# A change to a kernel

A Trainium2 kernel in raw Bass. Each change is traced through the code before it is run; then its result is given, and at the end why.

## The inputs

From the reference program:

~~~python
kernel_name = 'mk_conv_preact_d4_conv_nchw384_r2_9b6290'
~~~

The reference program's inputs, by name, type and shape:

~~~text
x: float32 [16, 192, 32, 32]
L0_conv_w_large: float32 [192, 1, 13, 13]
L0_conv_w_small: float32 [192, 1, 3, 3]
L0_conv_g_l: float32 [192]
L0_conv_b_l: float32 [192]
L0_conv_m_l: float32 [192]
L0_conv_v_l: float32 [192]
L0_conv_g_s: float32 [192]
L0_conv_b_s: float32 [192]
L0_conv_m_s: float32 [192]
L0_conv_v_s: float32 [192]
L0_conv_g_i: float32 [192]
L0_conv_b_i: float32 [192]
L0_conv_m_i: float32 [192]
L0_conv_v_i: float32 [192]
L1_conv_w_qkv: float32 [576, 192]
L1_conv_b_qkv: float32 [576]
L1_conv_w_proj: float32 [192, 192]
L1_conv_b_proj: float32 [192]
L1_conv_bias_table: float32 [49, 6]
L2_conv_W_proj: float32 [416, 192]
L2_conv_b_proj: float32 [416]
L2_conv_A_log: float32 [192, 16]
L2_conv_D: float32 [192]
L2_conv_dt_bias: float32 [192]
L2_conv_W_out: float32 [192, 192]
L2_conv_b_out: float32 [192]
L3_conv_W_proj: float32 [416, 192]
L3_conv_b_proj: float32 [416]
L3_conv_A_log: float32 [192, 16]
L3_conv_D: float32 [192]
L3_conv_dt_bias: float32 [192]
L3_conv_W_out: float32 [192, 192]
L3_conv_b_out: float32 [192]
~~~

## The kernel

This version passes the check below. Parts that the changes do not touch are left out, as marked.

~~~python
import numpy as np
from contextlib import ExitStack
import concourse.bass as bass
from concourse import mybir
F32 = mybir.dt.float32
BF16 = mybir.dt.bfloat16
ALU = mybir.AluOpType
ACT = mybir.ActivationFunctionType
AX = mybir.AxisListType
TAPS, STRIP, STRIPS, IMAGES = 13, 4, 8, 16
ROWS_PER_WINDOW, WINDOWS = 4, 4
J = 16
STEP, QUAD, QUADS = 12, 4, 3
GROUP_CH = 6
# ... lines 15 to 20 stand in the diff
        self.first = isinstance(it, int) and it == 0 and s == 0
    def count(self, per_step, more):
        return self.it * (2 * per_step) + (self.s * per_step + more)
    def channel(self, more):
        return self.it * (2 * STEP) + (self.s * STEP + more)
def conv_layer(nc, tag, x_src, x_dst, w, consts):
    ctx = ExitStack()
    with ctx:
        sb = lambda name, shape, dt=F32: ctx.enter_context(nc.sbuf_tensor(f"{tag}_{name}", shape, dt))
        ps = lambda name, shape: ctx.enter_context(nc.psum_tensor(f"{tag}_{name}", shape, F32))
        sem = lambda name: ctx.enter_context(nc.semaphore(f"{tag}_{name}"))
        PIX = STRIP * 32
        TAP_ROWS = ROWS_PER_WINDOW * TAPS
        COLS = (STRIPS + 3) * IMAGES
        KERNEL = 192 * J
        x = sb("x", [128, 192, PIX])
        toeplitz = [sb(f"toeplitz{i}", [128, STEP, 32, J]) for i in range(2)]
        xn = sb("xn", [128, 2, STEP, PIX])
        strips_t = [sb(f"strips_t{i}", [128, QUAD, COLS]) for i in range(2)]
        w_hi_mid = sb("w_hi_mid", [KT, 192, J], BF16)
        w_low = sb("w_low", [KT, 192, J], BF16)
        select = sb("select", [KT, 32, 128], BF16)
        shift_all = sb("shift_all", [128, 192])
        ident = sb("ident", [128, 128])
        strip_avg = sb("strip_avg", [128, 128])
        stats = sb("stats", [128, 4, 2, 6])
        moments = sb("moments", [128, 4, 2])
        g_mom = sb("g_mom", [128, 4, 2])
        var_eps = sb("var_eps", [128, 4])
        rstd = sb("rstd", [128, 4])
        shift = sb("shift", [128, 4])
# ... lines 52 to 69 stand in the diff
        norm_step, averaged, rstd_made, xn_made = sem("norm_step"), sem("averaged"), sem("rstd_made"), sem("xn_made")
        shifted = sem("shifted")
        stats_seen = sem("stats_seen")
        transposed, strips_made = sem("transposed"), sem("strips_made")
        t_filled, t_drained = sem("t_filled"), sem("t_drained")
        conv_done, added = sem("conv_done"), sem("added")
        PAIRS_OF_STEPS = STEPS // 2
        src = x_src.rearrange("b c h w -> b c (h w)")
        dst = x_dst.rearrange("b c h w -> b c (h w)")
        N_CONSTS = 13
        def schedule(eng, step):
            for s in range(2):
                step(Step(0, s))
            with eng.Fori(1, PAIRS_OF_STEPS - 1) as it:
                for s in range(2):
# ... lines 85 to 90 stand in the diff
            return not is_step(k, STEPS - 1)
        def has_next_pair(k):
            return not (isinstance(k.it, int) and k.it == PAIRS_OF_STEPS - 1)
        def channels(k, first, n):
            c0 = k.channel(first)
            return slice(c0, c0 + n) if isinstance(c0, int) else bass.ds(c0, n)
# ... lines 97 to 108 stand in the diff
                def load(first_pair):
                    for strip in range(STRIPS):
                        c0 = first_pair * (2 * STEP)
                        sl = slice(c0, c0 + 2 * STEP) if isinstance(c0, int) else bass.ds(c0, 2 * STEP)
                        sp.dma_start(x[IMAGES * strip:IMAGES * (strip + 1), sl, :],
                                     src[:, sl, PIX * strip:PIX * (strip + 1)]).then_inc(x_loaded, 16)
                def store(pair):
                    sp.wait_ge(added, pair * (2 * QUADS) + 2 * QUADS)
                    c0 = pair * (2 * STEP)
                    sl = slice(c0, c0 + 2 * STEP) if isinstance(c0, int) else bass.ds(c0, 2 * STEP)
                    for strip in range(STRIPS):
                        sp.dma_start(dst[:, sl, PIX * strip:PIX * (strip + 1)],
                                     x[IMAGES * strip:IMAGES * (strip + 1), sl, :]).then_inc(stored, 16)
                sp.wait_ge(power_made, 2)
# ... lines 123 to 130 stand in the diff
                    store(pair)
                sp.wait_ge(stored, 16 * STRIPS * PAIRS_OF_STEPS)
            @block.tensor
            def _(pe):
                def average(pair):
                    pe.wait_ge(norm_step, pair * 8 + 4)
                    nc.tensor.matmul(out_ps[:, 1, 0:8], strip_avg[:, :], moments[:].rearrange("p a b -> p (a b)"),
                                     start=True, stop=True).then_inc(averaged, 1)
                def transposes(k, q):
                    half, quad = (k.s, q) if q < QUADS else (1 - k.s, 0)
                    slot = (QUADS * k.s + q) % 2
                    if quad == 0:
                        pe.wait_ge(xn_made, k.count(1, 1 if q == 0 else 2))
                    if not (isinstance(k.it, int) and k.it == 0 and QUADS * k.s + q < 2):
                        pe.wait_ge(strips_made, k.count(QUADS, q - 1))
                    for i in range(QUAD):
                        last = nc.tensor.transpose(tr_ps[:, slot, PIX * i:PIX * (i + 1)],
                                                   xn[:, half, QUAD * quad + i, :], ident[:, :])
                    last.then_inc(transposed, 1)
                def build(k, fills):
                    for i in fills:
                        unit = i % 2
                        if k is None:
                            if i >= 2:
                                pe.wait_ge(t_drained, i - 1)
                            cs = slice(0, STEP)
                        else:
                            pe.wait_ge(t_drained, k.count(T_FILLS, T_FILLS + i - 1))
                            cs = channels(k, STEP, STEP)
                        for xi in range(X_PER_FILL):
                            for part, t in enumerate((w_hi_mid, w_low)):
                                last = nc.tensor.matmul(t_ps[:, unit, xi, 0:192],
                                                        select[:, X_PER_FILL * i + xi, :], t[:, cs, :],
                                                        start=(part == 0), stop=(part == 1))
                        last.then_inc(t_filled, 1)
                def convolve(k, q):
                    slot = (QUADS * k.s + q) % 2
                    if q == 0:
                        pe.wait_ge(t_drained, k.count(T_FILLS, T_FILLS))
                    pe.wait_ge(strips_made, k.count(QUADS, q + 1))
                    if not (isinstance(k.it, int) and k.it == 0 and QUADS * k.s + q < 2):
                        pe.wait_ge(added, k.count(QUADS, q - 1))
                    for i in range(QUAD):
                        for o in range(WINDOWS):
                            first = 4 * (WINDOWS - 1 - o)
                            last = nc.tensor.matmul(out_ps[:, slot, PIX * i:PIX * (i + 1)],
                                                    strips_t[slot][:, i, IMAGES * o:IMAGES * o + 128],
                                                    toeplitz[k.s][:, QUAD * q + i, :, first:first + 4],
# ... lines 179 to 184 stand in the diff
                        if has_next(k):
                            build(k, range(3 * q, min(3 * q + 3, T_FILLS)))
                        if k.s == 0 and q == 1 and has_next_pair(k):
                            if not k.first:
                                pe.wait_ge(added, k.count(QUADS, 0))
                            average(k.it + 1)
                            pe.wait_ge(norm_step, k.it * 8 + 13)
                        convolve(k, q)
                pe.wait_ge(consts_loaded, 16 * N_CONSTS)
                average(0)
                pe.wait_ge(weights_made, 1)
                build(None, range(T_FILLS))
                transposes(Step(0, 0), 0)
                schedule(pe, step)
            @block.scalar
            def _(act):
                def evacuate(k, i):
                    buf = 0 if k is None else 1 - k.s
                    act.wait_ge(t_filled, i + 1 if k is None else k.count(T_FILLS, T_FILLS + i + 1))
                    if k is not None and i == 0 and not k.first:
                        act.wait_ge(conv_done, k.count(QUADS, 0))
                    nc.scalar.activation(
                        toeplitz[buf][:, :, X_PER_FILL * i:X_PER_FILL * (i + 1), :].rearrange("p c x j -> p x c j"),
                        t_ps[:, i % 2, :, 0:192].rearrange("p x (c j) -> p x c j", j=J),
# ... lines 209 to 216 left out
            @block.vector
            def _(dve):
                def norm_stats(pair, cs):
                    dve.wait_ge(x_loaded, pair * (16 * STRIPS) + 16 * STRIPS)
                    for g in range(4):
                        for half in range(2):
                            last = nc.vector.bn_stats(stats[:, g, half, :],
                                                      x[:, cs(GROUP_CH * g + 3 * half, 3), :].rearrange("p c x -> p (c x)"))
                    last.then_inc(norm_step, 1)
                    dve.wait_ge(norm_step, pair * 8 + 1)
                    dve.sem_inc(stats_seen, 1)
                    for g in range(4):
                        last = nc.vector.bn_aggr(moments[:, g, :], stats[:, g, :, :].rearrange("p a b -> p (a b)"))
                    last.then_inc(norm_step, 1)
                    dve.wait_ge(norm_step, pair * 8 + 2)
                    nc.vector.tensor_tensor(g_mom[:, :, 0], moments[:, :, 0], moments[:, :, 0], ALU.mult).then_inc(norm_step, 1)
                    dve.wait_ge(norm_step, pair * 8 + 3)
                    nc.vector.tensor_tensor(moments[:, :, 1], moments[:, :, 1], g_mom[:, :, 0], ALU.add).then_inc(norm_step, 1)
                def norm_finish(pair):
                    dve.wait_ge(averaged, pair + 1)
                    nc.vector.tensor_copy(g_mom[:].rearrange("p a b -> p (a b)"), out_ps[:, 1, 0:8]).then_inc(norm_step, 1)
                    dve.wait_ge(norm_step, pair * 8 + 5)
                    nc.vector.tensor_tensor(var_eps[:, :], g_mom[:, :, 0], g_mom[:, :, 0], ALU.mult).then_inc(norm_step, 1)
                    dve.wait_ge(norm_step, pair * 8 + 6)
                    nc.vector.scalar_tensor_tensor(var_eps[:, :], g_mom[:, :, 1], 1e-5, var_eps[:, :],
                                                   ALU.add, ALU.subtract).then_inc(norm_step, 1)
                    dve.wait_ge(rstd_made, pair + 1)
                    nc.vector.scalar_tensor_tensor(shift[:, :], g_mom[:, :, 0], -1.0, rstd[:, :],
                                                   ALU.mult, ALU.mult).then_inc(norm_step, 1)
                    dve.wait_ge(norm_step, pair * 8 + 8)
                def normalise(pair, half, cs):
                    for g in range(2):
                        gg = 2 * half + g
                        last = nc.vector.tensor_scalar(
                            xn[:, half, GROUP_CH * g:GROUP_CH * (g + 1), :].rearrange("p c x -> p (c x)"),
                            x[:, cs(GROUP_CH * gg, GROUP_CH), :].rearrange("p c x -> p (c x)"),
                            rstd[:, gg:gg + 1], shift[:, gg:gg + 1], ALU.mult, ALU.add)
                    last.then_inc(xn_made, 1)
                def strips(k, q):
                    slot = (QUADS * k.s + q) % 2
                    dve.wait_ge(transposed, k.count(QUADS, q + 1))
                    if not (isinstance(k.it, int) and k.it == 0 and QUADS * k.s + q < 2):
                        dve.wait_ge(conv_done, k.count(QUADS, q - 1))
                    t = tr_ps[:, slot, :].rearrange("p (c m) -> p c m", c=QUAD)
                    nc.vector.tensor_copy(strips_t[slot][0:64, :, 2 * IMAGES:2 * IMAGES + 128], t[64:128, :, :])
                    nc.vector.tensor_copy(strips_t[slot][64:128, :, IMAGES:IMAGES + 128], t[0:64, :, :]).then_inc(strips_made, 1)
                def add(k, q):
                    slot = (QUADS * k.s + q) % 2
                    dve.wait_ge(conv_done, k.count(QUADS, q + 1))
# ... lines 266 to 268 left out
                    nc.vector.tensor_tensor(view, out_ps[:, slot, :].rearrange("p (c x y) -> p c y x", c=QUAD, y=STRIP),
                                            view, ALU.add).then_inc(added, 1)
                def in_pair(k, pairs_on):
                    c0 = k.it * (2 * STEP) + 2 * STEP * pairs_on
                    return lambda a, n: slice(c0 + a, c0 + a + n) if isinstance(c0, int) else bass.ds(c0 + a, n)
                def step(k):
                    nxt = in_pair(k, 1)
                    for q in range(QUADS):
                        if q + 1 < QUADS or has_next(k):
                            strips(k, q + 1)
                        if not (k.first and q == 0):
                            add(k, q - 1)
                        if not has_next_pair(k):
                            continue
                        if k.s == 0 and q == 0:
                            norm_stats(k.it + 1, nxt)
                        if k.s == 0 and q == 1:
                            norm_finish(k.it + 1)
                        if k.s == 1 and q == 0:
# ... lines 288 to 340 stand in the diff
                strips(Step(0, 0), 0)
                schedule(dve, step)
                add(Step(PAIRS_OF_STEPS - 1, 1), 2)
            @block.gpsimd
            def _(pool):
                def power(pair):
                    pool.wait_ge(norm_step, pair * 8 + 7)
# ... lines 348 to 353 stand in the diff
                                            ALU.add).then_inc(shifted, 1)
                def step(k):
                    add_shift(k)
                    if k.s == 0 and has_next_pair(k):
                        power(k.it + 1)
                pool.wait_ge(power_made, 1)
                nc.gpsimd.tensor_tensor(variances[:, :], variances[:, :], minus_half[0:96, :], ALU.pow).then_inc(power_made, 1)
                power(0)
                schedule(pool, step)
class Batch:
    def __init__(self, it, s):
        self.it, self.s = it, s
        self.first = isinstance(it, int) and it == 0 and s == 0
    def count(self, per_batch, more):
        return self.it * (2 * per_batch) + (self.s * per_batch + more)
CHUNK = 96
S_STEPS, S_RING, U_RING = 12, 4, 3
S_WINDOWS = 2 * S_STEPS
# ... lines 372 to 386 left out
FIRST_FILLS = ["norm", "de.0", "de.1", "de.2", "bc", "bt", "x.0", "x.1", "dx.0", "x.2", "dx.1", "dx.2"]
MAIN_FILLS = flat(fill_order(False, False))
EARLY = len(MAIN_FILLS) - len(flat(fill_order(True, False)))
class Fill:
    def __init__(self, it, per_pair, offset):
        self.number = it * per_pair + offset
# ... lines 393 to 397 left out
def ssm_layers(nc, x_src, x_dst, w2, w3, consts, images):
# ... lines 399 to 402 left out
    with ctx:
        sb = lambda name, shape, dt=F32: ctx.enter_context(nc.sbuf_tensor(f"{tag}_{name}", shape, dt))
        ps = lambda name, shape: ctx.enter_context(nc.psum_tensor(f"{tag}_{name}", shape, F32))
        sem = lambda name: ctx.enter_context(nc.semaphore(f"{tag}_{name}"))
        C, L, HALF = CHUNK, 1024, 512
# ... lines 408 to 410 left out
        xn = sb("xn", [C + 1, 2, 2, HALF])
# ... lines 412 to 453 left out
        x_loaded = sem("x_loaded")
# ... lines 455 to 497 left out
        def fill(n, name):
# ... lines 499 to 502 left out
            offset = len(FIRST_FILLS) - (0 if host.first else EARLY) + host.s * per
            return Fill(host.it, 2 * per, offset + flat(slots(host)).index(name))
        def ring(kind, i):
            return USES.index((kind, i)) % U_RING
        def await_place(eng, n, kind, i):
            use = USES.index((kind, i)) - U_RING
            if use < 0:
                if not n.first:
                    eng.wait_ge(scanned, n.count(SCANS, 2 * use + 2))
            elif USES[use][0] == "u":
                eng.wait_ge(scanned, n.count(SCANS, 2 * USES[use][1] + 2))
            elif n.first:
                eng.wait_ge(scanned, n.count(SCANS, 2 * USES[use - U_RING][1] + 2))
            else:
                eng.wait_ge(out_taken, before(n).count(3, USES[use][1] + 1))
# ... lines 518 to 520 left out
        def await_fill(eng, f):
            eng.wait_ge(filled, f.number + 1)
        def await_drained(eng, f):
            eng.wait_ge(drained, f.number + 1)
        def schedule(eng, prologue, early, late, tail):
# ... lines 526 to 532 left out
            for layer in range(2):
# ... lines 534 to 538 left out
                if last > first:
                    with eng.Fori(first, last) as it:
# ... lines 541 to 555 left out
        with nc.Block() as block:
            @block.sync
            def _(sp):
                def load(n):
                    sp.dma_start(x[:, :, :], image(sources, n).rearrange("(c p) h w -> p c (h w)", p=C)).then_inc(x_loaded, 16)
# ... lines 561 to 574 left out
                def load_c(n, q):
                    if not n.first:
                        sp.wait_ge(c_applied, n.count(S_STEPS, q - 3))
                    for par in range(2):
                        rows = c_dram[n.s].rearrange("(q i a) t -> q a i t", i=2, a=2)[q, par]
                        sp.dma_start(c_rep[64 * par:64 * par + 64, 2 * q:2 * q + 2, :],
                                     rows[None, :, :].to_broadcast([64, 2, L])).then_inc(c_loaded[q], 16)
                def load_delta(n, db):
                    sp.wait_ge(delta_made, n.count(3, db + 1))
                    if db == 2 and not n.first:
                        sp.sem_inc(delta_seen, 1)
                        sp.wait_ge(decay_made, n.count(TILES_S, 0))
                        sp.sem_inc(rep_free, 1)
# ... lines 588 to 591 left out
                def prologue(n):
                    load(n)
# ... lines 594 to 601 left out
                    sp.dma_start(xn[C:C + 1, :, :, :], consts["ones"]).then_inc(consts_loaded, 16)
                    sp.wait_ge(xn_made, 1)
                    load(after(n))
# ... lines 605 to 618 left out
                def late(n):
# ... lines 620 to 622 left out
                    if not is_last(n) and not is_last(m):
                        sp.wait_ge(xn_made, m.count(1, 1))
                        load(after(m))
# ... lines 626 to 628 left out
                    if not is_last(n):
# ... lines 630 to 632 left out
                        sp.sem_inc(c_store_seen, 1)
                        load_c(m, 0)
                        sp.wait_ge(decay_made, n.count(TILES_S, 16))
                        sp.sem_inc(rep_free, 1)
# ... lines 637 to 642 left out
            @block.tensor
            def _(pe):
                def fill_u(n, w):
# ... lines 646 to 651 left out
                    if not (n.first and w < U_RING):
                        await_place(pe, n, "u", w)
                        pe.sem_inc(window_free, 1)
                    for c in range(8):
                        k, g = divmod(c, 2)
                        for r in (2 * win, 2 * win + 1):
                            rows = slice(32 * r, 32 * r + 32)
                            for par in range(2):
                                at = 256 * g + 64 * k
                                made = nc.tensor.matmul(u_ps[64 * par:64 * par + 64, ring("u", w), r - 2 * win, at:at + 64],
                                                        dx_t[rows, n.s, db, k, 64 * g:64 * g + 64],
                                                        b_diag[rows, npq, c, par, :], start=True, stop=True)
                                if c == 7:
                                    made.then_inc(u_filled, 1)
# ... lines 666 to 682 left out
                def project(n, wt, db):
                    pe.wait_ge(xn_made, n.count(1, 1))
                    for ci in range(2):
                        for g in range(2):
                            last = nc.tensor.matmul(scratch[64 * g:64 * g + 64, :], wt[n.layer][:, ci, 64 * db:64 * db + 64],
                                                    xn[:, ci, g, :], start=(ci == 0), stop=(ci == 1))
                    last.then_inc(filled, 1)
                def project_bc(n):
                    pe.wait_ge(xn_made, n.count(1, 1))
                    for ci in range(2):
                        for i in range(4):
                            which, g = divmod(i, 2)
                            last = nc.tensor.matmul(scratch[32 * i:32 * i + 32, :], w_bc[n.layer][:, ci, 32 * which:32 * which + 32],
                                                    xn[:, ci, g, :], start=(ci == 0), stop=(ci == 1))
                    last.then_inc(filled, 1)
                def turn_b(n):
                    pe.wait_ge(bc_kept, n.count(1, 1))
                    pe.sem_inc(rows_seen, 1)
# ... lines 701 to 709 left out
                def project_out(host, n, q):
# ... lines 711 to 716 left out
                    pe.sem_inc(window_free, 1)
                    for db in range(3):
                        for g in range(2):
                            for e in range(2):
                                rows = slice(64 * g, 64 * g + 64)
# ... lines 722 to 775 left out
            @block.scalar
            def _(act):
                def exps(n, s):
# ... lines 779 to 781 left out
                    for npi in range(2):
# ... lines 783 to 785 left out
                        nc.scalar.activation(decay[:, 2 * (s % 2) + npi, :], delta_rep[:, db, :], ACT.Exp,
                                             scale=a_neg[:, n.layer, col:col + 1]).then_inc(decay_made, 1)
# ... lines 788 to 790 left out
                def take_norm(n):
# ... lines 792 to 794 left out
                    nc.scalar.activation(g_neg_mean[:, :], scratch[0:C, 0:2], ACT.Copy, scale=-1.0).then_inc(norm_step, 1)
# ... lines 796 to 801 left out
                    for ci in range(2):
                        last = nc.scalar.activation(var_eps[:, ci:ci + 1], g_mean_sq[:, ci:ci + 1], ACT.Identity,
                                                    scale=-1.0, bias=g_sq_eps[:, ci:ci + 1])
                    last.then_inc(norm_step, 1)
                def normalise(n):
                    act.wait_ge(shift_made, n.count(1, 1))
                    for ci in range(2):
                        for g in range(2):
                            last = nc.scalar.activation(by_lane(xn[0:C, ci, g, :]), of_half(x[:, ci, :], g), ACT.Identity,
                                                        scale=rstd[:, ci:ci + 1], bias=shift[:, ci:ci + 1])
                    last.then_inc(xn_made, 1)
                def take_delta(n, db):
# ... lines 814 to 821 left out
                    nc.scalar.activation(delta[:, db, :], delta[:, db, :], ACT.Exp, scale=-1.0).then_inc(soft_step, 1)
# ... lines 823 to 834 left out
                def take_x(n, db):
                    f = fill(n, f"x.{db}")
                    await_fill(act, f)
                    nc.scalar.activation(in_order(y_sb[:, n.s, db, :]), by_lane(scratch[:, :]), ACT.Copy,
                                         scale=d_skip[n.layer][:, db:db + 1])
# ... lines 840 to 915 left out
            @block.vector
            def _(dve):
                def scan(n, s, win, npi):
# ... lines 919 to 927 left out
                    t = slice(win * HALF, (win + 1) * HALF)
                    u = u_ps[:, ring("u", 2 * s + win), :, :].rearrange("p r (t n) -> p n (r t)", n=2)[:, npi]
                    start = 0.0 if win == 0 else h[:, s % S_RING, npi, HALF - 1:HALF]
                    nc.vector.tensor_tensor_scan(h[:, s % S_RING, npi, t], decay[:, 2 * (s % 2) + npi, t], u, start,
                                                 ALU.mult, ALU.add).then_inc(scanned, 1)
                def channel_stats(n, ci):
                    if ci == 0:
                        dve.wait_ge(x_loaded, n.count(16, 16))
# ... lines 936 to 938 left out
                def channel_moments(n):
                    dve.wait_ge(stats_made, n.count(4, 4))
                    dve.sem_inc(stats_seen, 1)
# ... lines 942 to 944 left out
                def diagonals(n, npq):
# ... lines 946 to 948 left out
                    b = b[:, :, None, :].to_broadcast([128, 16, 32, 2])
                    m = lane[:, :].rearrange("p (j i) -> p j i", i=2)[:, None, :, :].to_broadcast([128, 16, 32, 2])
                    nc.vector.tensor_tensor(b_diag[:, npq].rearrange("p c a (j i) -> p (c a) j i", i=2), b, m,
                                            ALU.mult).then_inc(diag_made, 1)
                def keep_y(n, db):
                    dve.wait_ge(y_summed, n.count(S_STEPS, 4 * db + 4))
                    nc.vector.tensor_tensor(y_sb[:, n.s, db, :], y_ps[:, :], y_sb[:, n.s, db, :], ALU.add).then_inc(y_kept, 1)
                def prologue(n):
# ... lines 957 to 963 left out
                    nc.vector.tensor_scalar(a_neg[:, :, :], a_neg[:, :, :], -1.0, None, ALU.mult).then_inc(consts_made, 1)
# ... lines 965 to 990 left out
            @block.gpsimd
            def _(pool):
                def apply_c(n, s):
# ... lines 994 to 998 left out
                    nc.gpsimd.tensor_tensor(view, view, c_rep[:, 2 * q:2 * q + 2, :], ALU.mult).then_inc(c_applied, 1)
                def power(n):
# ... lines 1001 to 1003 left out
                    nc.gpsimd.tensor_tensor(shift[:, :], g_neg_mean[:, :], rstd[:, :], ALU.mult).then_inc(shift_made, 1)
                def finish_delta(n, db):
                    pool.wait_ge(soft_step, n.count(6, 2 * db + 2))
                    nc.gpsimd.tensor_tensor(delta[:, db, :], relu[:, :], delta[:, db, :], ALU.add).then_inc(delta_made, 1)
                def make_dx(n, db):
# ... lines 1009 to 1016 left out
                    nc.gpsimd.tensor_tensor(view(dx[:, :]), view(x_kept[:, :]), d, ALU.mult).then_inc(dx_made, 1)
                def add_residual(n, q):
# ... lines 1019 to 1021 left out
                    nc.gpsimd.tensor_tensor(x_res[:, q, :], x_res[:, q, :], o_sb[:, q, :], ALU.add).then_inc(res_added, 1)
# ... lines 1023 to 1059 left out
MASK_ROWS = slice(64, 112)
A_FILLS = 59
DEN_AT = (3, 2, 1)
def quadrant(i):
    return slice(HEAD * i, HEAD * (i + 1))
def halo(tile):
# ... lines 1066 to 1068 left out
    return r0, r1, (r1 - r0) * TILE_W, (r1 - r0) * (TILE_W + PAD), (slice(0, PAD) if tx == 0 else slice(TILE_W - PAD, TILE_W))
def tile_at(tile):
    ty, tx = tile
    first = 512 * tx + 128 * ty
    return slice(first, first + 128)
def attention(nc, tag, x_src, x_dst, w, consts, batches):
    L, HALF = 1024, 512
    ctx = ExitStack()
    with ctx:
        sb = lambda name, shape, dt=F32: ctx.enter_context(nc.sbuf_tensor(f"{tag}_{name}", shape, dt))
        ps = lambda name, shape: ctx.enter_context(nc.psum_tensor(f"{tag}_{name}", shape, F32))
        sem = lambda name: ctx.enter_context(nc.semaphore(f"{tag}_{name}"))
        x = sb("x", [CHUNK, 2, L])
        x_res = sb("x_res", [CHUNK, 2, L])
        xn = sb("xn", [CHUNK, 2, L])
# ... lines 1084 to 1133 left out
        x_loaded, res_loaded, out_stored = sem("x_loaded"), sem("res_loaded"), sem("out_stored")
# ... lines 1135 to 1152 left out
        class Use:
            def __init__(self, n, offset):
                self.unit = (A_FILLS * n.s + offset) % 2
                self.number = n.it * (2 * A_FILLS) + (A_FILLS * n.s + offset)
                self.before = n.it * A_FILLS + (A_FILLS * n.s + offset) // 2
# ... lines 1158 to 1178 left out
        def await_all(eng, waits):
            for semaphore, value in waits:
                eng.wait_ge(semaphore, value)
                eng.sem_inc(wait_passed, 1)
        def await_fill(eng, f):
            eng.wait_ge(filled, f.number + 1)
        def await_drained(eng, f):
            eng.wait_ge(drained[f.unit], f.before + 1)
# ... lines 1187 to 1190 left out
        def schedule(eng, prologue, main, tail):
# ... lines 1192 to 1194 left out
            if last_pair > 1:
                with eng.Fori(1, last_pair) as it:
# ... lines 1197 to 1205 left out
        src = x_src.rearrange("b (c p) h w -> b p c (h w)", p=CHUNK)
# ... lines 1207 to 1211 left out
        with nc.Block() as block:
            @block.sync
            def _(sp):
                sp.dma_start(x[:, :, :], src[0]).then_inc(x_loaded, 16)
# ... lines 1216 to 1223 left out
                def load(n):
                    sp.dma_start(x[:, :, :], src[n.count(1, 0)]).then_inc(x_loaded, 16)
                def load_residual(n):
                    sp.dma_start(x_res[:, :, :], src[n.count(1, 0)]).then_inc(res_loaded, 16)
                def move_parts(n):
                    m = after(n)
                    q, k = 0, 1
                    for part, (t, made, k_made, places) in enumerate((
# ... lines 1232 to 1236 left out
                        sp.wait_ge(made, m.count(k_made, k_made))
# ... lines 1238 to 1241 left out
                        for base, out, side in places:
                            for first_row, h0, h1 in ((0 + 128 * side, 0, 4), (256 + 64 * side, 4, 6)):
                                rows = qk_dram[part, first_row:first_row + (h1 - h0) * HEAD, :].rearrange("(h d) t -> d h t", d=HEAD)
                                sp.dma_start(out[m.s][base:base + 32, h0:h1, :], rows).then_inc(part_loaded[part], 16)
# ... lines 1246 to 1260 left out
                def prologue():
                    load_residual(ZERO)
                    sp.wait_ge(xn_made, 1)
                    load(Batch(0, 1))
                    move_parts(None)
                    move_rows(None)
                def main(n):
                    if has(n, 2):
                        sp.wait_ge(xn_made, n.count(1, 2))
                        load(Batch(n.it + 1, n.s))
# ... lines 1271 to 1278 left out
            @block.tensor
            def _(pe):
# ... lines 1281 to 1287 left out
                def project(n):
                    m = after(n)
                    pe.wait_ge(xn_made, m.count(1, 1))
                    for j in range(3):
                        f = project_use(n, j)
                        await_unit(pe, f)
                        for half in range(2):
                            for c in range(2):
                                last = nc.tensor.matmul(work[:, f.unit, half, :], w_qk[:, c, 128 * j:128 * (j + 1)],
                                                        xn[:, c, half * HALF:(half + 1) * HALF],
                                                        start=(c == 0), stop=(c == 1))
                        last.then_inc(filled, 1)
                    for j in range(4):
                        f = project_use(n, 3 + j)
                        await_unit(pe, f)
                        for i in range(2):
                            for c in range(2):
                                last = nc.tensor.matmul(work[:, f.unit, i, 0:192], xn[:, c, tile_at(TILES[2 * j + i])], w_v[:, c, :],
# ... lines 1306 to 1347 left out
                def pass_b(n, g):
# ... lines 1349 to 1353 left out
                    for half in range(2):
                        t = slice(half * HALF, (half + 1) * HALF)
# ... lines 1356 to 1411 left out
            @block.scalar
            def _(act):
                def normalise(m):
# ... lines 1415 to 1418 left out
                    for c in range(2):
                        last = nc.scalar.activation(image(xn[:, c, :]), x[:, c, :].rearrange("p (y s x) -> p s y x", s=2, x=TILE_W), ACT.Identity,
                                                    scale=rstd[:, c:c + 1], bias=shift[:, c:c + 1])
                    last.then_inc(xn_made, 1)
                def take_qk(n):
# ... lines 1424 to 1428 left out
                    for j in range(3):
# ... lines 1430 to 1432 left out
                        nc.scalar.activation(qk1[:, j, :], whole, ACT.Identity, scale=qk_scale[:, j:j + 1],
                                             bias=qk_bias[:, j:j + 1]).then_inc(high_made, 1)
                        nc.scalar.activation(qk[:, j, :], whole, ACT.Identity, scale=qk_scale[:, j:j + 1],
# ... lines 1436 to 1439 left out
                def exps(n, g, i):
# ... lines 1441 to 1449 left out
                    act.sem_inc(drained[f.unit], 1)
# ... lines 1451 to 1463 left out
                def take_rows(n):
# ... lines 1465 to 1470 left out
                    act.sem_inc(drained[f.unit], 1)
# ... lines 1472 to 1497 left out
            @block.vector
            def _(dve):
                def norm_stats(m):
                    k = m.count(7, 0)
                    dve.wait_ge(x_loaded, m.count(16, 16))
                    for i in range(4):
                        c, half = divmod(i, 2)
                        last = nc.vector.bn_stats(stats[:, i, :], x[:, c, half * HALF:(half + 1) * HALF])
                    last.then_inc(norm_step, 1)
                    dve.wait_ge(norm_step, k + 1)
                    dve.sem_inc(stats_seen, 1)
                    for c in range(2):
                        last = nc.vector.bn_aggr(moments[:, c, :], stats[:, 2 * c:2 * c + 2, :].rearrange("p a b -> p (a b)"))
                    last.then_inc(norm_step, 1)
                    dve.wait_ge(norm_step, k + 2)
                    for c in range(2):
                        last = nc.vector.scalar_tensor_tensor(moments[:, c, 1:2], moments[:, c, 0:1],
                                                              moments[:, c, 0:1], moments[:, c, 1:2], ALU.mult, ALU.add)
                    last.then_inc(norm_step, 1)
                def norm_finish(f, m):
# ... lines 1518 to 1522 left out
                    for c in range(2):
                        last = nc.vector.scalar_tensor_tensor(var_eps[:, c:c + 1], g_mom[:, c, 0:1], g_mom[:, c, 0:1],
                                                              g_mom[:, c, 1:2], ALU.mult, ALU.subtract)
                    last.then_inc(norm_step, 1)
                    dve.wait_ge(norm_step, k + 4)
                    nc.vector.tensor_scalar(var_eps[:, :], var_eps[:, :], -1.0, 1e-5, ALU.mult, ALU.add).then_inc(norm_step, 1)
                    dve.wait_ge(rstd_made, m.count(1, 1))
                    nc.vector.scalar_tensor_tensor(shift[:, :], g_mom[:, :, 0], -1.0, rstd[:, :],
                                                   ALU.mult, ALU.mult).then_inc(norm_step, 2)
                def take_v(n):
# ... lines 1533 to 1535 left out
                    for j in range(4):
                        f = project_use(n, 3 + j)
                        await_fill(dve, f)
                        nc.vector.tensor_tensor(v[m.s][:, 2 * j:2 * j + 2, :], work[:, f.unit, :, 0:192],
                                                b_v[:, None, :].to_broadcast([128, 2, 192]), ALU.add).then_inc(drained[f.unit], 1)
# ... lines 1541 to 1548 left out
                def maxima(n):
# ... lines 1550 to 1569 left out
                    nc.vector.tensor_scalar(m_hi[:], m_max[:], -1.0, None, ALU.mult).then_inc(max_step, 1)
# ... lines 1571 to 1576 left out
                    nc.vector.tensor_tensor(pad_arg[:], pad_arg[:], m_lo[:], ALU.add).then_inc(max_step, 1)
# ... lines 1578 to 1583 left out
                def split_padding(n):
# ... lines 1585 to 1589 left out
                    nc.vector.tensor_tensor(pad_exp[:], pad_exp[:], pad_hi[:], ALU.subtract).then_inc(small_step, 1)
# ... lines 1591 to 1594 left out
                    nc.vector.tensor_tensor(rows4(4), by_group(pad_exp), by_group(pad_hi), ALU.subtract).then_inc(max_step, 2)
                def divide(n, g):
# ... lines 1597 to 1599 left out
                    nc.vector.tensor_tensor(att[:, g, :], att[:, g, :], den[:, :], ALU.mult).then_inc(att_made, 1)
# ... lines 1601 to 1616 left out
                def prologue():
                    norm_stats(ZERO)
                    dve.wait_ge(consts_loaded, 16 * N_CONSTS)
                    nc.vector.tensor_tensor(qk_bias[:, :], qk_bias[:, :], qk_scale[:, :], ALU.mult).then_inc(consts_made, 1)
# ... lines 1621 to 1658 left out
            def _(pool):
                def split(n):
                    m = after(n)
                    for j in range(3):
                        await_drained(pool, project_use(n, j))
                        nc.gpsimd.tensor_tensor(qk[:, j, :], qk[:, j, :], qk1[:, j, :], ALU.subtract).then_inc(rest_made, 1)
# ... lines 1665 to 1667 left out
                    for j in range(3):
                        nc.gpsimd.tensor_tensor(qk3[:, j, :], qk[:, j, :], qk2[:, j, :], ALU.subtract).then_inc(low_made, 1)
# ... lines 1670 to 1683 left out
def shape_constants():
# ... lines 1685 to 1717 left out
    centre = (dx[:, None] == 6) & (5 + np.arange(6)[None, :] == 6 + r[:, None])
    out["centre"] = np.repeat(centre.astype(np.float32), 192, 1)
    rule = np.zeros((116, 4, 63), np.float32)
    for base in (0, 64):
# ... lines 1722 to 1795 left out
~~~

## The check

Each version is built for the chip and then run in the instruction-level simulator with its race detector on. The run must end, and the outputs must be finite and agree with the reference within bounds. A version can fail by a data race, a semaphore race, a deadlock, NaN or inf, wrong values, a read of memory that it has not written, or a refusal by the build. The simulator fills memory that was never written with NaN and refuses most reads of bytes that still belong to an earlier tile. The race detector takes semaphore waits and drains, with what follows from them, as order. Queue order serves between TensorE's matmuls and transposes, except in the row-tile case below; on another engine it does not order a compute instruction's write after an earlier compute instruction's read, whatever the distance. It also counts as data races, when nothing orders them, two engines on one PSUM bank and 32-partition quadrant, reads included; two matmuls from different row tiles of one tiling mode into one bank and quadrant; and two Pool instructions in which different Q7 cores both read or both write the same 16 partitions, the cores being counted from each operand's start partition. A wait on an engine's compute instruction covers its earlier compute instructions. Most reads of SBUF or PSUM bytes last written under another tensor's name are refused, padding included.

## Change 1, to the kernel above

~~~diff
--- before.py
+++ after.py
@@ -15,6 +15,8 @@
 STEPS = 192 // STEP
 T_FILLS, X_PER_FILL = 8, 4
 KT = 116
+ROOM = 96
+WEIGHT_BLOCKS = [slice(0, 48), slice(48, 120), slice(120, 192)]
 class Step:
     def __init__(self, it, s):
         self.it, self.s = it, s
@@ -52,18 +54,21 @@
         minus_half = sb("minus_half", [128, 6])
         variances = sb("variances", [96, 6])
         factors_dram = nc.dram_tensor(f"{tag}_factors", [1, 3 * 192], F32).ap()
-        room0 = toeplitz[1][:].rearrange("p c x j -> p (c x j)")
-        room1 = xn[:].rearrange("p a c x -> p (a c x)")
+        room0 = x[:, ROOM + 48:192, :].rearrange("p c x -> p (c x)")
+        room1 = x[:, ROOM + 24:ROOM + 48, :].rearrange("p c x -> p (c x)")
+        room2 = x[:, ROOM:ROOM + 24, :].rearrange("p c x -> p (c x)")
         w_large = room0[0:TAP_ROWS, 0:KERNEL]
         scales = room0[:, KERNEL:KERNEL + 12 * 192]
         w_small = room1[0:TAP_ROWS, 0:6 * 192]
         centre = room1[0:TAP_ROWS, 6 * 192:2 * 6 * 192]
         toeplitz_rule = room1[0:KT, 2304:2304 + 4 * 63]
-        high_f32 = room1[0:TAP_ROWS, 0:KERNEL]
+        high_f32 = room2[0:TAP_ROWS, 0:KERNEL]
         t_ps = ps("t_ps", [128, 2, X_PER_FILL, 256])
         tr_ps = ps("tr_ps", [128, 2, 512])
         out_ps = ps("out_ps", [128, 2, 512])
         consts_loaded, weights_step, power_made = sem("consts_loaded"), sem("weights_step"), sem("power_made")
+        pool_weights_step, pool_weights_made = sem("pool_weights_step"), sem("pool_weights_made")
+        zeroed, scaled, shift_step = sem("zeroed"), sem("scaled"), sem("shift_step")
         variances_loaded = sem("variances_loaded")
         factors_stored, factors_loaded = sem("factors_stored"), sem("factors_loaded")
         weights_made, x_loaded, stored = sem("weights_made"), sem("x_loaded"), sem("stored")
@@ -85,6 +90,34 @@
                     step(Step(it, s))
             for s in range(2):
                 step(Step(PAIRS_OF_STEPS - 1, s))
+        kinds = scales.rearrange("p (k b c) -> p k b c", k=4, b=3)
+        g_scale, mean, offset, factor = (kinds[:, i] for i in range(4))
+        def weight_block(ops, eng, block, steps, made):
+            cs = WEIGHT_BLOCKS[block]
+            n = cs.stop - cs.start
+            by_j = lambda t, js: t.rearrange("p (j c) -> p j c", j=js)[:, :, cs]
+            scale = lambda branch, js: g_scale[0:TAP_ROWS, branch, None, cs].to_broadcast([TAP_ROWS, js, n])
+            full = w_large.rearrange("p (j c) -> p c j", j=J)[:, cs]
+            rest = high_f32.rearrange("p (c j) -> p c j", j=J)[:, cs]
+            some = by_j(w_large, J)[:, 5:11]
+            small_sum = by_j(w_small, 6)
+            base = 0 if block < 2 else 6
+            ops.tensor_tensor(small_sum, small_sum, scale(1, 6), ALU.mult)
+            ops.tensor_tensor(by_j(centre, 6), by_j(centre, 6), scale(2, 6), ALU.mult)
+            ops.tensor_tensor(by_j(w_large, J), by_j(w_large, J), scale(0, J), ALU.mult).then_inc(steps, 1)
+            eng.wait_ge(steps, base + 1)
+            ops.tensor_tensor(small_sum, small_sum, by_j(centre, 6), ALU.add).then_inc(steps, 1)
+            eng.wait_ge(steps, base + 2)
+            ops.tensor_tensor(some, some, small_sum, ALU.add).then_inc(steps, 1)
+            eng.wait_ge(steps, base + 3)
+            ops.tensor_copy(w_hi_mid[0:TAP_ROWS, cs], full).then_inc(steps, 1)
+            eng.wait_ge(steps, base + 4)
+            ops.tensor_tensor(rest, full, w_hi_mid[0:TAP_ROWS, cs], ALU.subtract).then_inc(steps, 1)
+            eng.wait_ge(steps, base + 5)
+            ops.tensor_copy(w_hi_mid[64:64 + TAP_ROWS, cs], rest)
+            ops.tensor_copy(w_low[0:TAP_ROWS, cs], rest).then_inc(steps, 1)
+            eng.wait_ge(steps, base + 6)
+            ops.tensor_tensor(w_low[0:TAP_ROWS, cs], rest, w_low[0:TAP_ROWS, cs], ALU.subtract).then_inc(made, 1)
         def is_step(k, number):
             return isinstance(k.it, int) and 2 * k.it + k.s == number
         def has_next(k):
@@ -97,12 +130,15 @@
         with nc.Block() as block:
             @block.sync
             def _(sp):
+                sp.dma_start(variances[:, :], w["variances"]).then_inc(variances_loaded, 16)
+                for strip in range(STRIPS):
+                    sp.dma_start(x[IMAGES * strip:IMAGES * (strip + 1), 0:2 * STEP, :],
+                                 src[:, 0:2 * STEP, PIX * strip:PIX * (strip + 1)]).then_inc(x_loaded, 16)
                 for r in range(ROWS_PER_WINDOW):
                     sp.dma_start(w_large[TAPS * r:TAPS * (r + 1), :].rearrange("p (j c) -> p j c", j=J),
                                  w["large"][3 - r:3 - r + J].rearrange("j x c -> x j c")).then_inc(consts_loaded, 16)
                     sp.dma_start(w_small[TAPS * r:TAPS * (r + 1), :].rearrange("p (j c) -> p j c", j=6),
                                  w["small"][8 - r:8 - r + 6].rearrange("j x c -> x j c")).then_inc(consts_loaded, 16)
-                sp.dma_start(variances[:, :], w["variances"]).then_inc(variances_loaded, 16)
                 for t, a in ((scales[:, 0:9 * 192], w["scales"]), (centre, consts["centre"]), (toeplitz_rule, consts["toeplitz_rule"]),
                              (ident[:], consts["ident"]), (strip_avg[:], consts["strip_avg"])):
                     sp.dma_start(t, a).then_inc(consts_loaded, 16)
@@ -123,8 +159,13 @@
                 sp.dma_start(factors_dram[0, :].rearrange("(p k) -> p k", k=6), variances[:, :]).then_inc(factors_stored, 16)
                 sp.wait_ge(factors_stored, 16)
                 sp.dma_start(scales[:, 9 * 192:12 * 192], factors_dram[:, :].to_broadcast([128, 3 * 192])).then_inc(factors_loaded, 16)
-                load(0)
-                with sp.Fori(1, PAIRS_OF_STEPS) as pair:
+                first_of_room = ROOM // (2 * STEP)
+                with sp.Fori(1, first_of_room) as pair:
+                    sp.wait_ge(x_loaded, pair * (16 * STRIPS))
+                    load(pair)
+                sp.wait_ge(weights_made, 1)
+                sp.wait_ge(pool_weights_made, 2)
+                with sp.Fori(first_of_room, PAIRS_OF_STEPS) as pair:
                     sp.wait_ge(x_loaded, pair * (16 * STRIPS))
                     load(pair)
                 with sp.Fori(0, PAIRS_OF_STEPS) as pair:
@@ -179,6 +220,8 @@
                                                     start=(o == 0), stop=(o == WINDOWS - 1))
                     last.then_inc(conv_done, 1)
                 def step(k):
+                    if k.s == 1 and not is_step(k, 1):
+                        pe.wait_ge(pool_weights_made, 2)
                     for q in range(QUADS):
                         if q + 1 < QUADS or has_next(k):
                             transposes(k, q + 1)
@@ -288,53 +331,32 @@
                             normalise(k.it + 1, 0, nxt)
                         if k.s == 1 and q == 2:
                             normalise(k.it + 1, 1, nxt)
+                cs0 = lambda a, n: slice(a, a + n)
                 def prepare():
-                    kinds = scales.rearrange("p (k b c) -> p k b c", k=4, b=3)
-                    g, m, b, factor = (kinds[:, i] for i in range(4))
                     nc.vector.memset(minus_half[:, :], -0.5)
                     nc.vector.memset(w_hi_mid[:, :, :], 0.0)
-                    nc.vector.memset(w_low[:, :, :], 0.0)
+                    nc.vector.memset(w_low[:, :, :], 0.0).then_inc(zeroed, 1)
                     for t in strips_t:
                         nc.vector.memset(t[:, :, :], 0.0)
                     dve.wait_ge(variances_loaded, 16)
                     nc.vector.tensor_scalar(variances[:, :], variances[:, :], 1e-5, None, ALU.add).then_inc(power_made, 1)
+                    norm_stats(0, cs0)
                     dve.wait_ge(consts_loaded, 16 * N_CONSTS)
                     for xo in range(32):
                         nc.vector.tensor_copy(select[:, xo, :].rearrange("p (r x) -> p r x", r=4),
                                               toeplitz_rule.rearrange("p (r u) -> p r u", r=4)[:, :, 31 - xo:63 - xo])
                     dve.wait_ge(factors_loaded, 16)
-                    nc.vector.tensor_tensor(g, g, factor, ALU.mult).then_inc(weights_step, 1)
-                    dve.wait_ge(weights_step, 1)
-                    scale = lambda branch, js: g[0:TAP_ROWS, branch, None, :].to_broadcast([TAP_ROWS, js, 192])
-                    by_j = lambda t, js: t.rearrange("p (j c) -> p j c", j=js)
-                    nc.vector.tensor_tensor(m, m, g, ALU.mult)
-                    nc.vector.tensor_tensor(by_j(w_small, 6), by_j(w_small, 6), scale(1, 6), ALU.mult)
-                    nc.vector.tensor_tensor(by_j(centre, 6), by_j(centre, 6), scale(2, 6), ALU.mult)
-                    nc.vector.tensor_tensor(by_j(w_large, J), by_j(w_large, J), scale(0, J), ALU.mult).then_inc(weights_step, 1)
-                    dve.wait_ge(weights_step, 2)
-                    nc.vector.tensor_tensor(b, b, m, ALU.subtract)
-                    nc.vector.tensor_tensor(w_small, w_small, centre, ALU.add).then_inc(weights_step, 1)
-                    dve.wait_ge(weights_step, 3)
-                    nc.vector.tensor_tensor(shift_all[:, :], b[:, 0, :], b[:, 1, :], ALU.add)
-                    some = w_large[:, 5 * 192:11 * 192]
-                    nc.vector.tensor_tensor(some, some, w_small, ALU.add).then_inc(weights_step, 1)
-                    dve.wait_ge(weights_step, 4)
-                    nc.vector.tensor_tensor(shift_all[:, :], shift_all[:, :], b[:, 2, :], ALU.add)
-                    full = w_large.rearrange("p (j c) -> p c j", j=J)
-                    rest = high_f32.rearrange("p (c j) -> p c j", j=J)
-                    nc.vector.tensor_copy(w_hi_mid[0:TAP_ROWS], full).then_inc(weights_step, 1)
-                    dve.wait_ge(weights_step, 5)
-                    nc.vector.tensor_tensor(rest, full, w_hi_mid[0:TAP_ROWS], ALU.subtract).then_inc(weights_step, 1)
-                    dve.wait_ge(weights_step, 6)
-                    nc.vector.tensor_copy(w_hi_mid[64:64 + TAP_ROWS], rest)
-                    nc.vector.tensor_copy(w_low[0:TAP_ROWS], rest).then_inc(weights_step, 1)
-                    dve.wait_ge(weights_step, 7)
-                    nc.vector.tensor_tensor(w_low[0:TAP_ROWS], rest, w_low[0:TAP_ROWS], ALU.subtract).then_inc(weights_step, 1)
-                    dve.wait_ge(weights_step, 8)
-                    dve.sem_inc(weights_made, 1)
+                    nc.vector.tensor_tensor(g_scale, g_scale, factor, ALU.mult).then_inc(scaled, 1)
+                    dve.wait_ge(scaled, 1)
+                    nc.vector.tensor_tensor(mean, mean, g_scale, ALU.mult).then_inc(shift_step, 1)
+                    dve.wait_ge(shift_step, 1)
+                    nc.vector.tensor_tensor(offset, offset, mean, ALU.subtract).then_inc(shift_step, 1)
+                    dve.wait_ge(shift_step, 2)
+                    nc.vector.tensor_tensor(shift_all[:, :], offset[:, 0, :], offset[:, 1, :], ALU.add).then_inc(shift_step, 1)
+                    dve.wait_ge(shift_step, 3)
+                    nc.vector.tensor_tensor(shift_all[:, :], shift_all[:, :], offset[:, 2, :], ALU.add).then_inc(shift_step, 1)
+                    weight_block(nc.vector, dve, 0, weights_step, weights_made)
                 prepare()
-                cs0 = lambda a, n: slice(a, a + n)
-                norm_stats(0, cs0)
                 norm_finish(0)
                 normalise(0, 0, cs0)
                 normalise(0, 1, cs0)
@@ -348,6 +370,8 @@
                     nc.gpsimd.tensor_tensor(rstd[:, :], var_eps[:, :], minus_half[:, 0:4], ALU.pow).then_inc(rstd_made, 1)
                 def add_shift(k):
                     pool.wait_ge(xn_made, k.count(1, 1))
+                    if k.first:
+                        pool.wait_ge(shift_step, 4)
                     cs = channels(k, 0, STEP)
                     view = x[:, cs, :]
                     nc.gpsimd.tensor_tensor(view, view, shift_all[:, cs, None].to_broadcast([128, STEP, PIX]),
~~~

### Trace

1. Hunks in diff order.
 - Adds `ROOM = 96` and `WEIGHT_BLOCKS` (0:48, 48:120, 120:192).
 - `room0`, `room1` and the new `room2` become views of `x` instead of `toeplitz[1]` and `xn`. New semaphores: `pool_weights_step`, `pool_weights_made`, `zeroed`, `scaled`, `shift_step`.
 - Adds `weight_block(ops, eng, block, steps, made)`.
 - SP: the variances load and the loads of pair 0 of `x` go first; `load(0)` goes away; the remaining loads split at `first_of_room`, with waits on `weights_made` and `pool_weights_made` between.
 - PE `step`: a wait `pool_weights_made` >= 2 on odd steps other than step 1.
 - DVE `prepare`: `norm_stats(0, cs0)` moves up, the shift chain gets `shift_step`, and the weights reduce to `weight_block(nc.vector, dve, 0, ...)`.
 - Pool `add_shift`: at the first step, a wait `shift_step` >= 4.

2. Do the new views fit? `x` has 192 channels of 128 floats per partition. `room0` is channels 144:192, 6144 floats; it needs 3072 + 12*192 = 5376. `room1` is channels 120:144, 3072 floats; it needs 2304 + 252 = 2556. `room2` is channels 96:120, 3072 floats, exactly `KERNEL`. The three are disjoint. All are views of `x`, so reads and writes share one name. This closes on the arithmetic.

3. Does any early `x` load overwrite the rooms? `first_of_room` = 96 // 24 = 4. Pair 0 covers channels 0:24, and `sp.Fori(1, first_of_room)` loads pairs 1 to 3, channels 24:96. Channels from 96 on are loaded only after `sp.wait_ge(weights_made, 1)` and `sp.wait_ge(pool_weights_made, 2)`. No overlap before those waits.

4. Counts of `x_loaded`: pair 0 adds 8*16 = 128. In the loop, pair 1 waits 128, pair 2 waits 256, pair 3 waits 384, and each then adds 128. `norm_stats(0)` waits 128 and only pair 0 can have raised it so far, since pair 1 is issued after 128. The counts are exact and unambiguous. `consts_loaded` gets 8 weight loads and 5 others, 13, matching `N_CONSTS = 13`.

5. DVE `prepare`, moved lines. `norm_stats(0, cs0)` reads `x[:, 0:24]`, loaded, and raises `norm_step` to 4. PE `average(0)` waits `norm_step` 4 and reads `moments`. Is the memset of `w_hi_mid` ordered before the later copy into it on the same engine? `dve.wait_ge(norm_step, 1)` waits on a later DVE instruction, which covers the memsets. `zeroed` is raised, and no printed line waits on it.

6. Shift chain. `g_scale` times `factor` raises `scaled`; DVE waits 1. `mean` raises `shift_step` 1, `offset` 2, the first sum 3, the second 4, with waits 1, 2, 3 between. Pool waits 4 before reading `shift_all`. That is ordered.

7. `weight_block` with block 0, on DVE: cs = 0:48, base 0, waits `weights_step` 1 to 6. The first three products write `w_small`, `centre` and `w_large`; the third increments, and wait 1 covers all three. Add gives 2, `some` add 3, copy to `w_hi_mid` 4, `rest` 5, the copies into partitions 64:116 and into `w_low` 6, and the final subtract raises `weights_made` to 1. Every two-input instruction starts its inputs at partition 0. `rest` is written over the same `cs` before it is read. PE `build(None, ...)` waits `weights_made` 1 and uses channels 0:12. All legal and ordered.

8. Who produces blocks 1 and 2? `weight_block` has `base = 0 if block < 2 else 6`, so blocks 1 and 2 are meant to share one semaphore, counted 0 to 12, and to raise `made` twice, which fits `pool_weights_made` >= 2. The question is where they are called. The only call in the diff is `weight_block(nc.vector, dve, 0, weights_step, weights_made)`. The Pool hunk adds only the `shift_step` wait. The rest of the Pool block is printed and untouched: `pool.wait_ge(power_made, 1)`, the `variances` power, `power(0)`, `schedule(pool, step)`, with `step` calling `add_shift` and `power`. No line calls `weight_block` with `nc.gpsimd`.

9. Could a left-out line raise `pool_weights_made`? The name is created by this diff (`sem("pool_weights_step"), sem("pool_weights_made")`), so an unchanged line cannot refer to it; every line that does is in the diff. Those are the creation and the two waits. Its value stays 0.

10. Follow SP: pairs 1 to 3 are loaded, `weights_made` reaches 1, then `sp.wait_ge(pool_weights_made, 2)` never passes. Pairs 4 to 7 are not loaded and no `store` is issued.

11. Follow PE: step 0 (s = 0) has no wait; step 1 is exempt by `not is_step(k, 1)`; step 2 has s = 0. While it runs step k, `build` makes step k+1, so steps 0 to 2 build channels 12:48, all inside block 0. Step 3 (it = 1, s = 1) would build channels 48:60 and first hits `pe.wait_ge(pool_weights_made, 2)`. It stops there. ACT waits for `t_filled`, DVE for `transposed`, and Pool for `xn_made`.

12. Could another fault come before the stall? Channels past 48 of `w_hi_mid` and `w_low` are zeros from the memset, and nothing reads them before the stall. Pair 1's stats read loaded channels 24:48. Pool's `add_shift` at step 0 writes `x[:, 0:12]` after `xn_made` 1, away from the rooms. `xn` and `toeplitz[1]` no longer hold constants, so their first users carry no leftover conflict. No race or unwritten read appears in the printed lines.

13. Weighing: two queues wait for a semaphore that nothing increments, on every schedule, and the first layer cannot end. Wrong weights past channel 48 would follow only if the waits passed. The forecast is a hang at the waits on `pool_weights_made`.

Verdict before the run: it deadlocks (chance of passing: 2 in 100).

### Result

The version deadlocked.

~~~text
DeadlockException: Deadlock detected!
simulate(): machine quiescent with 5 timeline(s) still parked — deadlock:
  The program has branches, so an instruction said to be still to come may never run.
  Core 0: PE is stuck at I-957 (EventSemaphore, just before kernel.py:188): l0_pool_weights_made (Sem104) is 0 and must be >= 2. Nothing found on this core adds to it.
  Core 0: SP is stuck at I-181 (RegisterMove): l0_pool_weights_made (Sem104) is 0 and must be >= 2. Nothing found on this core adds to it.
  Core 0: ACT is stuck at I-1442 (RegisterAlu, just before kernel.py:249): l0_t_filled (Sem122) is 32 and must be >= 33. PE I-786 (Matmult, kernel.py:203) adds 1 on each pass of its loop, and PE is stuck in that loop at I-957; 23 more instructions would add to it.
  Core 0: PL is stuck at I-28444 (FusedRegOps, just before kernel.py:377): l0_xn_made (Sem117) is 4 and must be >= 5. DVE I-1855 (TensorScalarPtr, kernel.py:293) would add 1, but comes 6 instructions after I-1841, where DVE is stuck; 1 more instruction would add to it.
  Core 0: DVE is stuck at I-1841 (EventSemaphore, just before kernel.py:304): l0_transposed (Sem120) is 10 and must be >= 11. PE I-761 (Matmult, kernel.py:188) adds 1 on each pass of its loop, and PE is stuck in that loop at I-957; 10 more instructions would add to it.
~~~

## Trying a fix

Steps 8 to 11 of the trace found this fault: `l0_pool_weights_made` is 0 against 2 for PE and SP, and nothing adds to it. A repair must run blocks 1 and 2 on Pool, after `zeroed` and `scaled`; before `power(0)` they need no later DVE work.

~~~diff
--- before.py
+++ after.py
@@ -383,4 +383,8 @@
                 pool.wait_ge(power_made, 1)
                 nc.gpsimd.tensor_tensor(variances[:, :], variances[:, :], minus_half[0:96, :], ALU.pow).then_inc(power_made, 1)
+                pool.wait_ge(zeroed, 1)
+                pool.wait_ge(scaled, 1)
+                for block in (1, 2):
+                    weight_block(nc.gpsimd, pool, block, pool_weights_step, pool_weights_made)
                 power(0)
                 schedule(pool, step)
~~~

Each block raises `pool_weights_made` once, so both waits pass. `scaled` brings the loaded constants and the scaled factors; `zeroed` orders the memsets. The counts run 1 to 6 and 7 to 12. The copy to partition 64 uses other Q7 cores than 128-partition instructions, but step waits stand on both sides of it. The channel ranges are disjoint from block 0. The remaining risk is a Pool refusal of mixed dtypes or a fault that the stall hid. Chance of passing: 88 in 100.

The patched version passed the check.

The run confirms that the two Pool calls end the hang and that nothing hidden behind it fails; the patched version was not run on a chip. The patch cures the fault. In it `power(0)`, and with it `xn` and the first convolution, comes after both Pool blocks. The words "must run blocks 1 and 2 on Pool" are too strict: by the code, calls on DVE after block 0 that raise the same semaphore would also meet the waits, but they would not hand the share to Pool.

## Why change 1 failed

The rule, that a wait which no increment can meet never ends, follows from the code and the message. Before the change, DVE computed all 192 channels itself and raised `weights_made` with `dve.sem_inc(weights_made, 1)`, so no wait depended on a share of the weights handed to Pool. A chip would hang too: the Trainium skill's page on debugging hangs names unsatisfiable semaphore waits as a cause.

The trace in hindsight. Steps 8 to 10 decided it and hold: one call of `weight_block`, a semaphore new in this diff, and so a value of 0 at both waits. Step 11 placed the stops of PE, ACT, DVE and Pool as the run showed them. Step 13's wrong weights past channel 48 stayed conditional on the waits passing; the patched version computes those channels on Pool. The finding did not rest on left-out lines.

To carry over. When a change adds a wait on a semaphore, as here for a share of the work meant for another engine, list every call that increments it and sum the total against each wait. A helper that can serve several blocks does nothing for the blocks it is not called for.
